# A change to a kernel

A Trainium2 kernel in raw Bass. Each change is traced through the code before it is run; then its result is given, and at the end why.

## The inputs

From the reference program:

~~~python
kernel_name = 'mk_audio_tower_d1_tok_audfeat256_r4_3b5fea'
~~~

The reference program's inputs, by name, type and shape:

~~~text
x: float32 [4, 750, 128]
L0_tok_kernel: float32 [3, 128, 64]
L0_tok_bias: float32 [64]
L0_tok_beta: float32 [64]
L0_tok_moving_mean: float32 [64]
L0_tok_moving_var: float32 [64]
L0_attn_Wqkv: float32 [64, 1536]
L0_attn_bqkv: float32 [1536]
L0_attn_W0: float32 [512, 64]
L0_attn_b0: float32 [64]
L0_ffn_w1s: float32 [255, 64]
L0_ffn_b1s: float32 [255]
L0_ffn_w2s: float32 [255, 64, 64]
L0_ffn_b2s: float32 [255, 64]
~~~

## The kernel

This version passes the check below. Parts that the changes do not touch are left out, as marked.

~~~python
from contextlib import ExitStack
import numpy as np
import concourse.bass as bass
from concourse import mybir
B, NIN, CIN = 4, 750, 128
TAPS, D = 3, 64
N = NIN - TAPS + 1
H = 8
NPAIR = H // 2
DEPTH = 8
NODES = 2 ** DEPTH - 1
LEAVES = 2 ** (DEPTH - 1)
P = 128
NT = -(-N // P)
START = [min(t * P, N - P) for t in range(NT)]
DUP = NT * P - N
TT = B * NT
XP = 125
XB = NIN // XP
T = B * N
NP3 = 250
QN = 3 * NP3
PAD = QN + 2
XW = T + 2
G = 32
OVG = 96
STAT = LEAVES * G
SLOTS = STAT + OVG * G
ST_TILES, OV_TILES = STAT // P, OVG * G // P
F_TILES = ST_TILES + OV_TILES
C_ONE, C_W, C_H, C_ID = D, D + 1, D + 1 + DEPTH, 2 * D + 1 + DEPTH
# ... lines 32 to 39 stand in the diff
    ALU = mybir.AluOpType
    ACT = mybir.ActivationFunctionType
    X = mybir.AxisListType.X
    ctx = ExitStack()
    with ctx:
        def sb(name, shape, dt=f32):
# ... lines 46 to 58 stand in the diff
        k32 = sb("k32", [P, 2, PAD])
        qk = sb("qk", [P, NT * P])
        vT = sb("vT", [P, 8, PAD])
        avT = sb("avT", [P, NPAIR, NT * P])
        xrow = sb("xrow", [P, TT, RW])
        xT2 = sb("xT2", [D + 1, NT * P])
        lm = sb("lm", [P, 2, NT, 256])
        L, M = lm[:, 0], lm[:, 1]
        ML = sb("ML", [P, NT, 256])
        gt = sb("gt", [P, NT, LEAVES])
        m7 = sb("m7", [P, TT, LEAVES], bf16)
        run = sb("run", [P, NT + 1, LEAVES], bf16)
        xin = lm[0:XP].rearrange("p a t n -> p (a t n)")[:, 0:B * XB * CIN].rearrange(
            "p (j c) -> p j c", c=CIN)
        sgn = avT[0:XP].rearrange("p j n -> p (j n)")[:, 0:B * XB * CIN // 2].bitcast(bf16).rearrange(
            "p (j c) -> p j c", c=CIN)
        wst = vT[:].rearrange("p j n -> p (j n)")[:, 0:3 * H * D]
# ... lines 76 to 79 left out
        kk = sb("kk", [P, TAPS, D])
# ... lines 81 to 90 left out
        w1T = sb("w1T", [D + 1, 256])
        idf = sb("idf", [P, P])
        idb = sb("idb", [P, P], bf16)
        idh = sb("idh", [P, P], f16)
        tri = sb("tri", [P, P], bf16)
# ... lines 96 to 102 stand in the diff
        dg = sb("dg", [P, 2, NPAIR, 2 * NT])
        at = sb("at", [P, 2, NPAIR, 2 * NT])
        ath = sb("ath", [P, 2, NPAIR, 2 * NT], f16)
        ln1 = sb("ln1", [P, 4, NT])
        ln2 = sb("ln2", [P, 4, NT])
        lg = sb("lg", [P, TT, DEPTH])
        rank = sb("rank", [P, TT])
        leaf = sb("leaf", [P, TT])
        sc = sb("sc", [P, 4, TT])
        slot = sb("slot", [P, TT], i32)
# ... lines 113 to 146 stand in the diff
            "x_hi", "x_lo", "xhat_T", "xhat_copied", "wq_split", "bn_ready", "kq_ready", "w1_T", "w1_copied",
            "h_plus_b0")]
        (s_uf, s_ue, s_score, s_max, s_exp, s_qc, s_kc, s_lo, s_prod, s_av) = [sem(n) for n in (
            "unit_filled", "unit_emptied", "scores", "maxima", "exps", "qk_hi_q", "qk_hi_k", "qk_lo", "qk_prod",
            "av_ready")]
        s_xin = [sem(f"x_in{b}") for b in range(B)]
        s_xsr = [sem(f"rows_in{r}") for r in range(NX)]
        s_outr = [sem(f"out_written{r}") for r in range(NO)]
        s_st = [sem(f"stacks_in{r}") for r in range(3)]
        (s_ex1, s_ex2, s_at, s_h2, s_c2, s_ss2, s_xh2, s_ml, s_lg, s_m7, s_rk, s_gelu) = [sem(n) for n in (
            "diag_shifted", "diag_exp", "at_ready", "h2_ready", "ln2_squares", "ln2_sumsq", "xhat2_ready",
            "masked_logits", "path_logits", "leaf_masks", "ranks", "gelu_done")]
# ... lines 159 to 167 stand in the diff
            def link(ins):
                n[0] += 1
                ins.then_inc(s, 1)
                engine.wait_ge(s, n[0])
            return link
# ... lines 173 to 187 left out
        unit_no = {k: n for n, k in enumerate(units)}
        def diag_unit(w):
            return unit_no[("v", w + 1, 0) if w + 1 < NU else ("d", w, 0)]
        def routing(b, eng, ops, link):
# ... lines 192 to 195 left out
            link(ops.tensor_scalar(gt[:, :, 0:LEAVES - 1], L[:, :, 0:LEAVES - 1], 0.0, None, ALU.is_gt))
# ... lines 197 to 204 left out
            ops.tensor_tensor(ML[:, :, 0:NODES], M[:, :, 0:NODES], L[:, :, 0:NODES], ALU.mult).then_inc(s_ml, 1)
            t0 = b * NT
            link(ops.tensor_tensor(m7[:, t0:t0 + NT, :], M[:, :, LEAVES - 1:NODES],
                                   valid[:].unsqueeze(2).to_broadcast([P, NT, LEAVES]), ALU.mult))
            if b >= 1:
                link(ops.tensor_tensor(run[:, 0, :], run[:, NT, :], ones[:], ALU.mult))
            for j in range(NT):
                link(ops.tensor_tensor(run[:, j + 1, :], run[:, j, :], m7[:, t0 + j, :], ALU.add))
# ... lines 213 to 215 left out
        def _(sp):
            xv = x.rearrange("b (j p) c -> p (b j) c", p=XP)
            for b in range(B):
                sp.dma_start(xin[:, b * XB:(b + 1) * XB, :], xv[:, b * XB:(b + 1) * XB, :]).then_inc(s_xin[b], 16)
                if b == 0:
                    sp.dma_start(kk[:], k_tok.rearrange("t c o -> c t o")).then_inc(s_par, 16)
                    for n, v in enumerate((bias, beta, mean, var, b0)):
                        sp.dma_start(par[:, n, :], v.partition_broadcast(P)).then_inc(s_par, 16)
            sp.dma_start(wst[0:D, :], Wqkv).then_inc(s_w, 16)
            sp.dma_start(wst[D:P, :], Wqkv).then_inc(s_w, 16)
            for a in range(2):
                sp.dma_start(bqn[a * D:(a + 1) * D], bqkv.rearrange("(g d h) -> d g h", g=3, d=D)).then_inc(s_bq, 16)
            w0v = W0.rearrange("(d j a) o -> a d j o", j=NPAIR, a=2)
            for a in range(2):
                sp.dma_start(w0p[a * D:(a + 1) * D, :, :], w0v[a]).then_inc(s_w0, 16)
            sp.dma_start(w1n[:, 0, :], w1s[0:P, :]).then_inc(s_w1, 16)
            sp.dma_start(w1n[0:NODES - P, 1, :], w1s[P:NODES, :]).then_inc(s_w1, 16)
            sp.dma_start(w1T[D:D + 1, 0:NODES], b1s.unsqueeze(0)).then_inc(s_b1, 16)
# ... lines 234 to 247 stand in the diff
                if w >= 3:
                    sp.wait_ge(s_score, 2 * NT * (w - 2))
                for a in range(2):
                    src = slice(a * D, (a + 1) * D)
                    for half_ in range(2):
                        dst = slice(half_ * D, (half_ + 1) * D)
# ... lines 254 to 271 stand in the diff
                if k >= NX:
                    for t in range(4 * (k - NX), 4 * (k - NX) + 4):
                        sp.wait_ge(s_outr[t % NO], 16 * (t // NO + 1))
                sp.dma_start(xs[:, k % NX], rv[:, 4 * k:4 * k + 4, :]).then_inc(s_xsr[k % NX], 16)
            for k in range(ST_TILES // 4):
                load_rows(k)
            sp.wait_ge(s_goff, 1)
            groups = sp.value_load(nact[0:1, 0:1], min_val=0, max_val=OVG)
            for k in range(ST_TILES // 4, F_TILES // 4):
                with sp.If(groups > 4 * (4 * k - ST_TILES)):
                    load_rows(k)
            for k in range(ST_TILES - NO, ST_TILES):
                sp.wait_ge(s_outr[k % NO], 16 * (k // NO + 1))
            for k in range(ST_TILES, F_TILES):
                with sp.If(groups > 4 * (k - ST_TILES)):
                    sp.wait_ge(s_outr[k % NO], 16 * (k // NO + 1))
        @block.gpsimd
        def _(pool):
            gp = nc.gpsimd
            link = chain(pool, ps_)
            gp.memset(half[:], -0.5)
            gp.memset(ones[:], 1.0)
            gp.memset(xrow[:], 0.0)
# ... lines 295 to 301 stand in the diff
            link(gp.affine_select(out=idf[:], in_=idf[:], compare_op=ALU.not_equal, fill=1.0, base=0,
                                  pattern=[[-1, P]], channel_multiplier=1))
            link(gp.memset(sel[0:D, 0:1], 1.0))
# ... lines 305 to 320 stand in the diff
                             pattern=[[1, P]], channel_multiplier=-1)
            link(gp.affine_select(out=tri[:], in_=tri[:], compare_op=ALU.is_gt, fill=0.0, base=0,
                                  pattern=[[1, P]], channel_multiplier=-1))
            gp.iota(giota[:], pattern=[[1, OVG]], base=0, channel_multiplier=0, allow_small_or_imprecise_dtypes=True)
            for lv in range(DEPTH - 1):
                gp.memset(pw2[:, lv:lv + 1], float(2 ** (DEPTH - 2 - lv)))
            link(gp.memset(xrow[:, 0, C_ID:C_ID + 1].bitcast(i32), BIG))
            link(gp.memset(w1T[D:D + 1, NODES:256], 0.0))
            pool.sem_inc(s_id, 1)
            pool.wait_ge(s_par, 16 * 6)
            link(gp.tensor_scalar(bnA[:], par[:, 3, :], BN_EPS, 1.0, ALU.add, ALU.mult))
            link(gp.tensor_tensor(bnA[:], bnA[:], half[:], ALU.pow))
            link(gp.tensor_tensor(bnC[:], par[:, 0, :], par[:, 2, :], ALU.subtract))
            link(gp.tensor_tensor(bnC[:], bnC[:], bnA[:], ALU.mult))
            link(gp.tensor_tensor(bnC[:], bnC[:], par[:, 1, :], ALU.add))
            gp.tensor_scalar(bnA[:], bnA[:], 4.0, 0.0, ALU.mult, ALU.add).then_inc(s_bn, 1)
            pool.wait_ge(s_fill, 16)
            for t in range(TT):
                b, j = divmod(t, NT)
                gp.iota(xrow[:, t, C_ID:C_ID + 1].bitcast(i32), pattern=[[0, 1]], base=b * N + START[j],
                        channel_multiplier=1)
            link(gp.memset(xrow[:, :, C_ONE:C_ONE + 1], 1.0))
            for b in range(B):
                bt = slice(b * NT, (b + 1) * NT)
                pool.wait_ge(s_sum, b + 1)
                link(gp.tensor_scalar(ln1[:, 2, :], ln1[:, 1, :], 1.0 / D, LN_EPS, ALU.mult, ALU.add))
# ... lines 347 to 349 left out
                gp.tensor_tensor(xrow[:, bt, C_H:C_ID], xrow[:, bt, C_H:C_ID],
                                 par[:, 4:5, :].to_broadcast([P, NT, D]), ALU.add).then_inc(s_hb, 1)
            def qk_lo(w):
# ... lines 353 to 359 left out
                gp.tensor_tensor(qk[:, 0:N], q32[:, c, 0:N], k32[:, c, 0:N], ALU.mult).then_inc(s_prod, 1)
            def ln2_squares(b):
                pool.wait_ge(s_h2, b + 1)
                bt = slice(b * NT, (b + 1) * NT)
                link(gp.tensor_scalar(ln2[:, 2, :], ln2[:, 0, :], -1.0 / D, 0.0, ALU.mult, ALU.add))
                link(gp.tensor_tensor(cent[:], xrow[:, bt, C_H:C_ID],
                                      ln2[:, 2, :].unsqueeze(2).to_broadcast([P, NT, D]), ALU.add))
                gp.tensor_tensor(sq[:], cent[:], cent[:], ALU.mult).then_inc(s_c2, 1)
            def ln2_x(b):
                pool.wait_ge(s_ss2, b + 1)
                bt = slice(b * NT, (b + 1) * NT)
                link(gp.tensor_scalar(ln2[:, 2, :], ln2[:, 1, :], 1.0 / D, LN_EPS, ALU.mult, ALU.add))
                link(gp.tensor_tensor(ln2[:, 3, :], ln2[:, 2, :], half[:, 0:NT], ALU.pow))
                gp.tensor_tensor(xrow[:, bt, 0:D], cent[:],
                                 ln2[:, 3, :].unsqueeze(2).to_broadcast([P, NT, D]), ALU.mult).then_inc(s_xh2, 1)
# ... lines 375 to 386 left out
            pool.wait_ge(s_gelu, 1)
            for t in range(TT):
                gp.indirect_dma_start(rows, bass.IndirectOffsetOnAxis(slot[:, t:t + 1].bitcast(u32), 0),
                                      xrow[:, t, :], None, bounds_check=SLOTS - 1,
                                      oob_is_err=False).then_inc(s_seg, 16)
# ... lines 392 to 401 stand in the diff
                gp.indirect_dma_start(outf, bass.IndirectOffsetOnAxis(ids.bitcast(u32), 0), yo[:, k % NO, :], None,
# ... lines 403 to 411 stand in the diff
        @block.tensor
        def _(pe):
            mm = nc.tensor.matmul
            pe.wait_ge(s_id, 1)
            pe.wait_ge(s_w1, 32)
            nc.tensor.transpose(U[0:D, 0:P], w1n[:, 0, :], idf[:])
            nc.tensor.transpose(U[0:D, P:NODES], w1n[0:NODES - P, 1, :],
                                idf[0:NODES - P, 0:NODES - P]).then_inc(s_w1p, 1)
            def x_blocks(b):
# ... lines 421 to 423 left out
                xp = S[0][:, 512 * (b % 2):512 * (b % 2) + 384].bitcast(bf16).rearrange("p (j n) -> p j n", j=XB)
                for j in range(XB):
                    last = nc.tensor.transpose(xp[:, j, 0:XP], sgn[:, b * XB + j, :], idb[0:XP, 0:XP])
                last.then_inc(s_xtp, 1)
            def conv(b):
# ... lines 429 to 432 left out
                for j in range(NT):
                    o = 512 * (b % 2) + j * D
                    for k in range(TAPS):
                        last = mm(S[1][:, o:o + D], xT[:, b % 2, START[j] + k:START[j] + k + P], kq[:, k, :],
                                  start=(k == 0), stop=(k == TAPS - 1))
                last.then_inc(s_cv, 1)
            def xhat_T(b):
# ... lines 440 to 443 left out
                for j in range(NT):
                    last = nc.tensor.transpose(xp[:, j * P:(j + 1) * P], xhl[:, j].rearrange("p a d -> p (a d)"),
                                               idh[:])
                last.then_inc(s_xhp, 1)
# ... lines 448 to 454 left out
            def fill(unit):
                if unit_no[unit]:
                    pe.wait_ge(s_ue, unit_no[unit])
            def project(kind, w):
                b, j = divmod(w, NPAIR)
                fill((kind, w, 0))
                base = "qkv".index(kind) * T + b * N
                for s in range(3):
                    r0, g = divmod(base + s, 3)
                    for a in range(2):
                        last = mm(U[:, 256 * s:256 * s + NP3], wq[:, a, g * H * D + j * P:g * H * D + (j + 1) * P],
                                  xhT[:, r0:r0 + NP3], start=(a == 0), stop=(a == 1))
                if kind == "v" and w >= 1:
                    last = diagonal(w - 1)
                last.then_inc(s_uf, 1)
            def diagonal(w):
                pe.wait_ge(s_prod, w + 1)
                for t in range(NT):
                    last = mm(U[:, U_D + t:U_D + t + NT + 1:NT], qk[:, START[t]:START[t] + P], sel[:],
                              start=True, stop=True)
                return last
            def broadcast(b, j):
# ... lines 477 to 479 left out
                for t in range(NT):
                    for a in range(2):
                        for hd in range(2):
                            i = hd * NT + t
                            last = mm(U[hd * D:(hd + 1) * D, t * P:(t + 1) * P],
                                      ath[:, a, j, i:i + 1].to_broadcast([P, D]), idh[:],
                                      start=(a == 0), stop=(a == 1))
                last.then_inc(s_uf, 1)
            def out_proj(b):
                if b == 0:
                    pe.wait_ge(s_w0, 32)
                pe.wait_ge(s_av, NPAIR * (b + 1))
                fill(("o", b, 0))
                for t in range(NT):
                    for j in range(NPAIR):
                        last = mm(U[:, t * D:(t + 1) * D], avT[:, j, t * P:(t + 1) * P], w0p[:, j, :],
                                  start=(j == 0), stop=(j == NPAIR - 1))
                last.then_inc(s_uf, 1)
            def x2_T(b):
                pe.wait_ge(s_xh2, b + 1)
                fill(("t", b, 0))
                for t in range(NT):
                    last = nc.tensor.transpose(U[0:D + 1, t * P:(t + 1) * P], xrow[:, b * NT + t, 0:D + 1], idf[:])
                last.then_inc(s_uf, 1)
            def logits(b, n):
                fill(("l", b, n))
                if n == 0:
                    pe.wait_ge(s_w1c, 1)
                    pe.wait_ge(s_b1, 16)
                for t in range(3):
                    last = mm(U[:, t * 256:(t + 1) * 256], xT2[:, (3 * n + t) * P:(3 * n + t + 1) * P], w1T[:],
                              start=True, stop=True)
                last.then_inc(s_uf, 1)
            def ranks(b):
                pe.wait_ge(s_m7, b + 1)
                fill(("r", b, 0))
                for t in range(NT):
                    mm(U[:, t * P:(t + 1) * P], tri[:], m7[:, b * NT + t, :], start=True, stop=False)
                    last = mm(U[:, t * P:(t + 1) * P], ones[:], run[:, t, :], start=False, stop=True)
                last.then_inc(s_uf, 1)
# ... lines 520 to 534 left out
            def scores(u, i):
# ... lines 536 to 541 left out
                for a in range(2):
                    for c0, c1 in ((0, 512), (512, N)):
                        last = mm(S[n % 3][:, c0:c1], kst[:, u % 3, a, hd, START[t]:START[t] + P],
                                  qst[:, u % 3, hd, c0:c1], start=(a == 0), stop=(a == 1))
                last.then_inc(s_score, 1)
# ... lines 547 to 552 left out
            for u in range(NU + NPAIR):
                for i in range(2 * NT):
# ... lines 555 to 558 left out
                    if i == 5 and u + AHEAD == NU:
                        fill(("d", NU - 1, 0))
# ... lines 561 to 563 left out
            pe.wait_ge(s_m7, B)
            pe.wait_ge(s_ue, len(units))
            mm(U[:, 0:1], run[:, NT, :], ones[:, 0:1], start=True, stop=True).then_inc(s_cnt, 1)
            pe.wait_ge(s_og, 1)
            mm(U[:, 128:256], og[:].to_broadcast([P, P]), tri[:], start=True, stop=True)
# ... lines 569 to 628 stand in the diff
            act.wait_ge(s_w1p, 1)
            sc_.copy(w1T[0:D, 0:NODES], U[0:D, 0:NODES])
            act.wait_ge(s_id, 1)
            sc_.mul(w1T[0:D, NODES:256], idf[0:D, 0:1], 0.0).then_inc(s_w1c, 1)
            def x_copy(b):
# ... lines 634 to 636 left out
                xp = S[0][:, 512 * (b % 2):512 * (b % 2) + 384].bitcast(bf16).rearrange("p (j n) -> p j n", j=XB)
                sc_.copy(xT[:, b % 2, :].rearrange("p (j n) -> p j n", j=XB), xp[:, :, 0:XP]).then_inc(s_xtc, 1)
            x_copy(0)
            x_copy(1)
            for b in range(B):
# ... lines 642 to 644 left out
                sc_.copy(xhl[:, :, 0, :], sq[:]).then_inc(s_hi, 1)
# ... lines 646 to 648 left out
                xp = S[2][:, 512 * (b % 2):512 * (b % 2) + 384].bitcast(f16)
                sc_.copy(xhT[:, b * N:b * N + START[-1]], xp[:, 0:START[-1]])
                sc_.copy(xhT[:, b * N + START[-1]:(b + 1) * N], xp[:, (NT - 1) * P:]).then_inc(s_xhT, 1)
            def diag_copy(w):
# ... lines 653 to 655 left out
                return sc_.copy(dg[:, b % 2, j, :], U[:, U_D:U_D + 2 * NT])
            def qkv_out(kind, w):
# ... lines 658 to 665 left out
                dst = {"q": q32[:, w % 2, 0:QN], "k": k32[:, w % 2, 0:QN], "v": vT[:, w % 8, 0:QN]}[kind]
                base = "qkv".index(kind) * T + b * N
                for s in range(3):
                    g = (base + s) % 3
                    bv = (bq8 if kind == "q" else bq)[:, g * NPAIR + j:g * NPAIR + j + 1]
                    last = sc_.activation(dst.rearrange("p (n s) -> p n s", s=3)[:, :, s],
                                          U[:, 256 * s:256 * s + NP3], ACT.Identity, bias=bv,
                                          scale=D ** -0.5 if kind == "q" else 1.0)
                if kind == "v" and w >= 1:
                    last = diag_copy(w - 1)
                last.then_inc(s_ue, 1)
# ... lines 677 to 684 left out
            def diag_exp(b):
                act.wait_ge(s_ex1, b + 1)
                sc_.activation(at[:, b % 2], at[:, b % 2], ACT.Exp).then_inc(s_ex2, 1)
            def extra(u, n):
# ... lines 689 to 692 left out
                if kind == "t":
                    act.wait_ge(s_uf, unit_no[("t", b, 0)] + 1)
                    sc_.copy(xT2[:], U[0:D + 1, 0:NT * P]).then_inc(s_ue, 1)
                elif kind == "l":
# ... lines 697 to 699 left out
                    sc_.copy(L[:, 3 * k:3 * k + 3, :].rearrange("p t n -> p (t n)"),
                             U[:, 0:768]).then_inc(s_ue, 1)
# ... lines 702 to 704 left out
            for u in range(NU + NPAIR):
                for i in range(2 * NT):
# ... lines 707 to 711 left out
                        act.wait_ge(s_uf, unit_no[("d", NU - 1, 0)] + 1)
                        diag_copy(NU - 1).then_inc(s_ue, 1)
                    if i == 2 and u % NPAIR == 0 and u >= NPAIR:
                        diag_exp(u // NPAIR - 1)
                    if i in (6, 8, 10):
# ... lines 717 to 737 stand in the diff
            link = chain(dve, vs)
            def signs(b):
                dve.wait_ge(s_xin[b], 16)
                v.tensor_scalar(sgn[:, b * XB:(b + 1) * XB, :], xin[:, b * XB:(b + 1) * XB, :], 0.0, 0.5,
                                ALU.is_ge, ALU.subtract).then_inc(s_sgn, 1)
            signs(0)
            dve.wait_ge(s_par, 16 * 6)
            v.tensor_scalar(kq[:], kk[:], 0.0, 0.5, ALU.is_ge, ALU.subtract).then_inc(s_kq, 1)
            signs(1)
            for b in range(B):
                bt = slice(b * NT, (b + 1) * NT)
# ... lines 749 to 753 left out
                hv = xrow[:, bt, C_H:C_ID]
                cv = S[1][:, 512 * (b % 2):512 * (b % 2) + NT * D].rearrange("p (t d) -> p t d", t=NT)
                if b == 0:
                    dve.wait_ge(s_fill, 16)
                v.tensor_tensor(hv, cv, bnA[:].unsqueeze(1).to_broadcast([P, NT, D]), ALU.mult).then_inc(s_h, 1)
                dve.wait_ge(s_h, b + 1)
                link(v.tensor_tensor(hv, hv, bnC[:].unsqueeze(1).to_broadcast([P, NT, D]), ALU.add))
                link(v.tensor_reduce(ln1[:, 0, :], hv, X, ALU.add))
                link(v.tensor_scalar(ln1[:, 0, :], ln1[:, 0, :], -1.0 / D, None, ALU.mult))
                link(v.tensor_tensor(cent[:], hv, ln1[:, 0, :].unsqueeze(2).to_broadcast([P, NT, D]), ALU.add))
                if b >= 1:
                    dve.wait_ge(s_xhl, b)
                link(v.tensor_tensor(sq[:], cent[:], cent[:], ALU.mult))
                v.tensor_reduce(ln1[:, 1, :], sq[:], X, ALU.add).then_inc(s_sum, 1)
                dve.wait_ge(s_rs, b + 1)
                v.tensor_tensor(sq[:], cent[:], ln1[:, 3, :].unsqueeze(2).to_broadcast([P, NT, D]),
                                ALU.mult).then_inc(s_xn, 1)
                if b == 0:
                    dve.wait_ge(s_w, 32)
                    for g in range(3):
                        gs = slice(g * H * D, (g + 1) * H * D)
                        src = wst[:, gs].rearrange("p (d h) -> p h d", h=H)
# ... lines 776 to 778 left out
                        last = v.tensor_tensor(lo, src, hi, ALU.subtract)
                    last.then_inc(s_wq, 1)
                    dve.wait_ge(s_bq, 32)
# ... lines 782 to 785 left out
                    v.tensor_scalar(bq8[:], bq[:], D ** -0.5, None, ALU.mult).then_inc(s_bn, 1)
# ... lines 787 to 792 left out
            def maxima(u, i):
# ... lines 794 to 796 left out
                v.tensor_reduce(nm[:, b % 2, j, i:i + 1], S[n % 3][:, 0:N], X, ALU.max, negate=True).then_inc(s_max, 1)
            def diag_weights(b):
# ... lines 799 to 801 left out
                v.tensor_tensor(at[:, b % 2], dg[:, b % 2], nm[:, b % 2], ALU.add).then_inc(s_ex1, 1)
# ... lines 803 to 809 left out
            def extra(u, n):
# ... lines 811 to 815 left out
                if kind == "bc":
# ... lines 817 to 823 left out
                    v.tensor_tensor(avT[:, k, e:], vt[:, c:N], U[:, e:NT * P], ALU.mult).then_inc(s_av, 1)
                    dve.wait_ge(s_av, NPAIR * b + k + 1)
                    dve.sem_inc(s_ue, 1)
                elif kind == "o":
# ... lines 828 to 830 left out
                    v.tensor_tensor(hv, U[:, 0:NT * D].rearrange("p (t d) -> p t d", t=NT), hv,
                                    ALU.add).then_inc(s_ue, 1)
                    dve.wait_ge(s_ue, unit_no[("o", b, 0)] + 1)
                    v.tensor_reduce(ln2[:, 0, :], hv, X, ALU.add).then_inc(s_h2, 1)
                elif kind == "r":
                    dve.wait_ge(s_uf, unit_no[("r", b, 0)] + 1)
                    rm = ML[:, :, 0:LEAVES]
                    v.tensor_tensor(rm, U[:, 0:NT * P].rearrange("p (t n) -> p t n", t=NT), m7[:, bt, :],
                                    ALU.mult).then_inc(s_ue, 1)
                    dve.wait_ge(s_ue, unit_no[("r", b, 0)] + 1)
                    v.tensor_reduce(rank[:, bt], rm, X, ALU.add).then_inc(s_rk, 1)
            def ln2_sumsq(b):
                dve.wait_ge(s_c2, b + 1)
                v.tensor_reduce(ln2[:, 1, :], sq[:], X, ALU.add).then_inc(s_ss2, 1)
            def path_logits(b):
                dve.wait_ge(s_ml, b + 1)
                for lv in range(DEPTH):
                    n = 2 ** lv
                    last = v.tensor_reduce(lg[:, b * NT:(b + 1) * NT, lv], ML[:, :, n - 1:2 * n - 1], X, ALU.add)
                last.then_inc(s_lg, 1)
# ... lines 851 to 878 left out
            link(v.tensor_reduce(leaf[:], lgb, X, ALU.add))
            v.scalar_tensor_tensor(lg[:], lg[:], -1.0, lg[:], ALU.mult, ALU.max).then_inc(s_abs, 1)
            dve.wait_ge(s_cnt, 1)
            link(v.tensor_scalar(ogi[:, 0:1], U[:, 0:1], -1.0, float(G - 1), ALU.add, ALU.max))
            link(v.tensor_scalar(ogi[:, 1:2], ogi[:, 0:1], 5, None, ALU.arith_shift_right))
            v.tensor_copy(og[:], ogi[:, 1:2]).then_inc(s_og, 1)
            dve.wait_ge(s_pre, 1)
            v.tensor_copy(ovb[:], U[:, 128:256])
            link(v.tensor_copy(endg[:, 0:1], U[:, 256:257]))
            v.tensor_scalar(ind[:], giota[:], endg[:, 0:1], None, ALU.is_ge).then_inc(s_ind, 1)
            om = lm[:].rearrange("p a t n -> p (a t n)")[:, 0:TT * LEAVES // 2].bitcast(bf16).rearrange(
                "p (t n) -> p t n", t=TT)
            link(v.tensor_tensor(om, m7[:], ovb[:].unsqueeze(1).to_broadcast([P, TT, LEAVES]), ALU.mult))
            n = LEAVES // 2
            while n >= 16:
                link(v.tensor_tensor(om[:, :, 0:n], om[:, :, 0:n], om[:, :, n:2 * n], ALU.add))
                n //= 2
            link(v.tensor_reduce(sc[:, 0, :], om[:, :, 0:2 * n], X, ALU.add))
            link(v.tensor_scalar(sc[:, 0, :], sc[:, 0, :], float(G), float(STAT - G), ALU.mult, ALU.add))
            link(v.tensor_scalar(leaf[:], leaf[:], float(G), None, ALU.mult))
            link(v.tensor_tensor(sc[:, 0, :], sc[:, 0, :], leaf[:], ALU.subtract))
            link(v.tensor_scalar(sc[:, 1, :], rank[:], float(G), None, ALU.is_ge))
            link(v.tensor_tensor(sc[:, 0, :], sc[:, 0, :], sc[:, 1, :], ALU.mult))
            link(v.tensor_tensor(sc[:, 1, :], leaf[:], rank[:], ALU.add))
            link(v.tensor_tensor(sc[:, 2, :], sc[:, 0, :], sc[:, 1, :], ALU.add))
            link(v.tensor_scalar(sc[:, 3, 0:1], valid[:, NT - 1:NT], -float(BIG), float(BIG), ALU.mult, ALU.add))
            dup = sc[:, 2, :].rearrange("p (b t) -> p b t", b=B)[:, :, NT - 1]
            link(v.tensor_scalar(dup, dup, sc[:, 3, 0:1], None, ALU.add))
            v.tensor_copy(slot[:], sc[:, 2, :]).then_inc(s_slot, 1)
# ... lines 908 to 966 stand in the diff
def kernel(**inputs):
    import concourse.bacc as _bacc
    from concourse import mybir as _mybir
    from concourse.bass_utils import run_bass_kernel_spmd as _run
    nc = _bacc.Bacc("TRN2", target_bir_lowering=False, num_devices=1)
# ... lines 972 to 981 left out
~~~

## The check

Each version is built for the chip and then run in the instruction-level simulator with its race detector on. The run must end, and the outputs must be finite and agree with the reference within bounds. A version can fail by a data race, a semaphore race, a deadlock, NaN or inf, wrong values, a read of memory that it has not written, or a refusal by the build. The simulator fills memory that was never written with NaN and refuses most reads of bytes that still belong to an earlier tile. The race detector takes semaphore waits and drains, with what follows from them, as order. Queue order serves between TensorE's matmuls and transposes, except in the row-tile case below; on another engine it does not order a compute instruction's write after an earlier compute instruction's read, whatever the distance. It also counts as data races, when nothing orders them, two engines on one PSUM bank and 32-partition quadrant, reads included; two matmuls from different row tiles of one tiling mode into one bank and quadrant; and two Pool instructions in which different Q7 cores both read or both write the same 16 partitions, the cores being counted from each operand's start partition. A wait on an engine's compute instruction covers its earlier compute instructions. Most reads of SBUF or PSUM bytes last written under another tensor's name are refused, padding included.

## Change 1, to the kernel above

~~~diff
--- before.py
+++ after.py
@@ -32,8 +32,8 @@
 RW = C_ID + 1
 BIG = 1 << 20
 LN_EPS, BN_EPS = 1e-5, 1e-3
-PT = [42, 10, 2, 0]
-PENT = 170
+T01, T23, T45, T6 = 0, 4, 20, 84
+LOWN = T6 + 64
 def tower(nc, x, k_tok, bias, beta, mean, var, Wqkv, bqkv, W0, b0, w1s, b1s, w2s, b2s, rows, out):
     f32, f16, bf16, i32, u32 = (mybir.dt.float32, mybir.dt.float16, mybir.dt.bfloat16,
                                 mybir.dt.int32, mybir.dt.uint32)
@@ -46,13 +46,13 @@
             return ctx.enter_context(nc.sbuf_tensor(name, shape, dt))
         def sem(name):
             return ctx.enter_context(nc.semaphore(name))
-        wtab = sb("wtab", [P, PENT * D])
+        w7 = sb("w7", [D + 1, LEAVES * D])
         pool_a = sb("pool_a", [P, 13 * PAD])
         st = pool_a[:, 0:6 * 3 * PAD // 2].bitcast(f16).rearrange("p (r a h n) -> p r a h n", r=3, a=3, h=2)
         qst, kst = st[:, :, 0], st[:, :, 1:3]
         hl0 = 6 * 3 * PAD // 2
         hl = pool_a[:, hl0:hl0 + 4 * PAD].bitcast(f16).rearrange("p (r k s n) -> p r k s n", r=2, k=2, s=2)
-        btab = pool_a[0:32, 0:F_TILES * D].rearrange("p (k o) -> p k o", o=D)
+        wlow = pool_a[0:D + 1, 0:(LOWN + 2) * D]
         xhT = sb("xhT", [P, XW], f16)
         wq = sb("wq", [P, 2, 3 * H * D], f16)
         q32 = sb("q32", [P, 2, PAD])
@@ -96,7 +96,6 @@
         tri_i = sb("tri_i", [P, P], bf16)
         ones = sb("ones", [P, P], bf16)
         sel = sb("sel", [P, 2])
-        gmask = sb("gmask", [P, 4])
         valid = sb("valid", [P, NT])
         nm = sb("nm", [P, 2, NPAIR, 2 * NT])
         sm = sb("sm", [P, 2, NPAIR, 2 * NT])
@@ -113,34 +112,33 @@
         pw2 = sb("pw2", [P, DEPTH - 1])
         ogi = sb("ogi", [P, 2], i32)
         og = sb("og", [P, 1], bf16)
-        endg = sb("endg", [P, OV_TILES])
+        endg = sb("endg", [P, 1])
         ovb = sb("ovb", [P, LEAVES], bf16)
         giota = sb("giota", [P, OVG])
-        gmaskp = sb("gmaskp", [32, 4])
-        shift = sb("shift", [32, OV_TILES], i32)
-        lamp = sb("lamp", [32, OVG])
-        oidx = sb("oidx", [32, 2, OV_TILES], i32)
         ind = sb("ind", [P, OVG], bf16)
         lami = sb("lami", [1, OVG], i32)
         act_f = sb("act_f", [1, OVG + 1])
         nact = sb("nact", [1, 1], i32)
         NX = 4
         xs = vT[:].rearrange("p j n -> p (j n)")[:, 0:NX * 4 * RW].rearrange("p (r t c) -> p r t c", r=NX, t=4)
-        ZW = DEPTH * D + 32
         z0 = NX * 4 * RW
-        z = vT[:].rearrange("p j n -> p (j n)")[:, z0:z0 + 3 * ZW].rearrange("p (r c) -> p r c", r=3)
-        zT = avT[:].rearrange("p j n -> p (j n)")[:, 0:3 * 512].rearrange("p (r c) -> p r c", r=3)
-        eT = avT[0:32].rearrange("p j n -> p (j n)")[:, 3 * 512:3 * 640].rearrange("p (r c) -> p r c", r=3)
+        wy = vT[:].rearrange("p j n -> p (j n)")[:, z0:z0 + 2 * DEPTH * D].rearrange("p (r c) -> p r c", r=2)
+        yv = vT[:].rearrange("p j n -> p (j n)")[:, z0 + 2 * DEPTH * D:z0 + 4 * DEPTH * D].rearrange(
+            "p (r c) -> p r c", r=2)
+        xsT = avT[0:D + 1].rearrange("p j n -> p (j n)")[:, 0:3 * 512].rearrange("p (r c) -> p r c", r=3)
         NO = 8
         yo = lm[:].rearrange("p a t n -> p (a t n)")[:, 0:NO * D].rearrange("p (r c) -> p r c", r=NO)
         S = [ctx.enter_context(nc.psum_tensor(f"S{i}", [P, 1024], f32)) for i in range(3)]
         U = ctx.enter_context(nc.psum_tensor("U", [P, 1024], f32))
         U_D = 1000
-        def y_bank(k):
-            return ([S[2], U][k // 2 % 2])[:, 512 * (k % 2):512 * (k % 2) + 512]
-        (s_par, s_w, s_bq, s_w0, s_w1, s_b1, s_tab, s_btab, s_fill, s_id, s_seg) = [
+        NY = 6
+        def y_bank(n):
+            return ([S[1], S[2], U][n // 2 % 3])[:, 512 * (n % 2):512 * (n % 2) + 512]
+        def banks(k):
+            return k + 3 * max(0, k - ST_TILES)
+        (s_par, s_w, s_bq, s_w0, s_w1, s_b1, s_tab, s_low, s_fill, s_id, s_seg) = [
             sem(n) for n in ("params_in", "wqkv_in", "bq_in", "w0_in", "w1_in",
-                             "b1_in", "table_in", "btab_in", "rows_filled", "consts_ready", "scatter_done")]
+                             "b1_in", "table_in", "low_table_in", "rows_filled", "consts_ready", "scatter_done")]
         (s_sgn, s_xtp, s_xtc, s_cv, s_h, s_sum, s_rs, s_xn, s_hi, s_xhl, s_xhp, s_xhT, s_wq, s_bn, s_kq, s_w1p,
          s_w1c, s_hb) = [sem(n) for n in (
             "signs", "x_blocks_T", "x_blocks_copied", "conv_done", "h_ready", "ln_sums", "ln_rstd", "ln_x",
@@ -159,9 +157,8 @@
         (s_cnt, s_og, s_pre, s_ind, s_lam, s_goff, s_slot, s_abs, s_ovb) = [sem(n) for n in (
             "leaf_counts", "leaf_groups", "group_prefix", "group_index", "group_leaf", "group_offsets", "slots",
             "abs_logits", "ovb")]
-        (s_z, s_zp, s_zc, s_y, s_yo) = [sem(n) for n in (
-            "z_ready", "z_T", "zT_copied", "y_ready", "rows_out")]
-        s_ob = [sem(f"overflow_bias_in{k}") for k in range(OV_TILES)]
+        (s_xp, s_xc, s_y, s_yv, s_wy, s_yo) = [sem(n) for n in (
+            "xs_T", "xsT_copied", "y_ready", "y_moved", "weighted", "rows_out")]
         vs, ps_, as_ = sem("vector_step"), sem("pool_step"), sem("scalar_step")
         def chain(engine, s):
             n = [0]
@@ -234,14 +231,10 @@
             sp.wait_ge(s_id, 1)
             sp.dma_start(rows.rearrange("(t p) c -> p t c", p=P),
                          xrow[:, 0:1, :].to_broadcast([P, F_TILES, RW])).then_inc(s_fill, 16)
-            tv = wtab[:].rearrange("p (e o) -> p e o", o=D)
             wv = w2s.rearrange("n d o -> d n o")
-            for i, lv in enumerate((6, 4, 2, 0)):
-                n = 2 ** lv
-                dst = tv[0:D, PT[i]:PT[i] + 2 * n, :].rearrange("p (e r) o -> p e r o", r=2)
-                for r in range(2):
-                    sp.dma_start(dst[:, :, r, :], wv[:, n - 1:2 * n - 1, :]).then_inc(s_tab, 16)
-                sp.dma_start(tv[D:P, PT[i]:PT[i] + 2 * n, :], wv[:, 2 * n - 1:4 * n - 1, :]).then_inc(s_tab, 16)
+            sp.dma_start(w7[0:D, :].rearrange("p (n o) -> p n o", o=D), wv[:, LEAVES - 1:, :]).then_inc(s_tab, 16)
+            sp.dma_start(w7[D:D + 1, :].rearrange("p (n o) -> p n o", o=D),
+                         b2s[LEAVES - 1:, :].unsqueeze(0)).then_inc(s_tab, 16)
             for w in range(NU):
                 r, c = w % 3, w % 2
                 sp.wait_ge(s_lo, 2 * w + 2)
@@ -254,18 +247,16 @@
                         sp.dma_start(qst[dst, r, a, 0:QN], hl[src, c, 0, half_, 0:QN]).then_inc(s_st[r], 16)
                         sp.dma_start(kst[dst, r, :, a, 0:QN], hl[src, c, 1, :, 0:QN]).then_inc(s_st[r], 16)
             sp.wait_ge(s_score, 2 * NT * NU)
-            for g in range(4):
-                for lv in range(DEPTH):
-                    row = btab[g * 8 + lv:g * 8 + lv + 1, 0:ST_TILES, :]
-                    first = 2 ** lv - 1
-                    if lv <= 5:
-                        n, rep = 2 ** lv, ST_TILES // 2 ** lv
-                        src = b2s[first:first + n, :].unsqueeze(0).unsqueeze(2).to_broadcast([1, n, rep, D])
-                        row = row.rearrange("p (n r) o -> p n r o", r=rep)
-                    else:
-                        m = 2 ** (lv - 5)
-                        src = b2s[first:first + m * ST_TILES, :].rearrange("(a k m) o -> m a k o", a=1, m=m)[g * m // 4]
-                    sp.dma_start(row, src).then_inc(s_btab, 16)
+            tv = wlow.rearrange("p (e o) -> p e o", o=D)
+            bv = b2s.unsqueeze(0)
+            for rows_, src in ((slice(0, D), wv), (slice(D, D + 1), bv)):
+                for lv, e0 in ((0, T01), (2, T23), (4, T45)):
+                    n = 2 ** lv
+                    dst = tv[rows_, e0:e0 + 4 * n, :].rearrange("p (e c s) o -> p e c s o", c=2, s=2)
+                    for c in range(2):
+                        sp.dma_start(dst[:, :, c, 0, :], src[:, n - 1:2 * n - 1, :]).then_inc(s_low, 16)
+                        sp.dma_start(dst[:, :, c, 1, :], src[:, 2 * n - 1 + c:4 * n - 1:2, :]).then_inc(s_low, 16)
+                sp.dma_start(tv[rows_, T6:T6 + 64, :], src[:, 63:127, :]).then_inc(s_low, 16)
             rv = rows.rearrange("(t p) c -> p t c", p=P)
             sp.wait_ge(s_seg, 16 * TT)
             def load_rows(k):
@@ -295,7 +286,6 @@
             gp.memset(xhT[:, T:XW], 0.0)
             gp.memset(run[:, 0, :], 0.0)
             gp.memset(sel[:], 0.0)
-            gp.memset(gmask[:], 1.0)
             gp.memset(valid[:], 1.0)
             gp.memset(idf[:], 0.0)
             link(gp.memset(tri[:], 1.0))
@@ -305,16 +295,6 @@
             link(gp.memset(sel[D:P, 1:2], 1.0))
             gp.affine_select(out=valid[:, NT - 1:NT], in_=valid[:, NT - 1:NT], compare_op=ALU.is_ge, fill=0.0,
                              base=-DUP, pattern=[[0, 1]], channel_multiplier=1)
-            link(gp.affine_select(out=gmask[:], in_=gmask[:], compare_op=ALU.is_ge, fill=0.0, base=0,
-                                  pattern=[[-G, 4]], channel_multiplier=1))
-            link(gp.affine_select(out=gmask[:], in_=gmask[:], compare_op=ALU.is_ge, fill=0.0, base=G - 1,
-                                  pattern=[[G, 4]], channel_multiplier=-1))
-            link(gp.memset(gmaskp[:], 1.0))
-            link(gp.affine_select(out=gmaskp[:], in_=gmaskp[:], compare_op=ALU.is_ge, fill=0.0, base=0,
-                                  pattern=[[-8, 4]], channel_multiplier=1))
-            link(gp.affine_select(out=gmaskp[:], in_=gmaskp[:], compare_op=ALU.is_ge, fill=0.0, base=7,
-                                  pattern=[[8, 4]], channel_multiplier=-1))
-            link(gp.iota(shift[:], pattern=[[0, OV_TILES]], base=0, channel_multiplier=1))
             gp.tensor_copy(idb[:], idf[:])
             gp.tensor_copy(idh[:], idf[:])
             gp.affine_select(out=tri_i[:], in_=tri[:], compare_op=ALU.is_ge, fill=0.0, base=0,
@@ -392,10 +372,6 @@
             outf = out.rearrange("b n o -> (b n) o")
             pool.wait_ge(s_goff, 1)
             groups = pool.value_load(nact[0:1, 0:1], min_val=0, max_val=OVG)
-            def overflow_bias(kk):
-                gp.indirect_dma_start(btab[:, ST_TILES + kk, :], None, b2s,
-                                      bass.IndirectOffsetOnAxis(oidx[:, 0, kk:kk + 1].bitcast(u32), 0),
-                                      bounds_check=NODES - 1, oob_is_err=False).then_inc(s_ob[kk], 16)
             def rows_out(k):
                 pool.wait_ge(s_yo, k + 1)
                 ids = xs[:, (k // 4) % NX, k % 4, C_ID:C_ID + 1]
@@ -403,9 +379,6 @@
                                       bounds_check=T - 1, oob_is_err=False).then_inc(s_outr[k % NO], 16)
             for k in range(ST_TILES):
                 rows_out(k)
-                if k < OV_TILES:
-                    with pool.If(groups > 4 * k):
-                        overflow_bias(k)
             for k in range(ST_TILES, F_TILES):
                 with pool.If(groups > 4 * (k - ST_TILES)):
                     rows_out(k)
@@ -569,60 +542,69 @@
             mm(U[:, 256:257], tri_i[:], og[:], start=True, stop=True).then_inc(s_pre, 1)
             pe.wait_ge(s_ind, 1)
             mm(U[0:32, 512:512 + OVG], ones[:, 0:32], ind[:], start=True, stop=True).then_inc(s_lam, 1)
-            tv = wtab[:].rearrange("p (e o) -> p e o", o=D)
-            pe.wait_ge(s_tab, 16 * 12)
-            pe.wait_ge(s_btab, 16 * 32)
-            def z_T(k):
-                pe.wait_ge(s_z, k + 1)
-                if k >= 2:
-                    pe.wait_ge(s_zc, k - 1)
-                zp = S[0][:, 512 * (k % 2):512 * (k % 2) + 512]
-                ep = S[1][0:32, 512 * (k % 2):512 * (k % 2) + P]
-                for i in range(4):
-                    nc.tensor.transpose(zp[:, i * P:(i + 1) * P], z[:, k % 3, i * P:(i + 1) * P], idf[:])
-                nc.tensor.transpose(ep, z[:, k % 3, 512:ZW], idf[:]).then_inc(s_zp, 1)
+            tv = wlow.rearrange("p (e o) -> p e o", o=D)
+            pe.wait_ge(s_tab, 16 * 2)
+            pe.wait_ge(s_low, 16 * 26)
+            def xs_T(m):
+                pe.wait_ge(s_xsr[m % NX], 16 * (m // NX + 1))
+                if m >= 2:
+                    pe.wait_ge(s_xc, m - 1)
+                for t in range(4):
+                    last = nc.tensor.transpose(S[0][0:D + 1, 512 * (m % 2) + t * P:512 * (m % 2) + (t + 1) * P],
+                                               xs[:, m % NX, t, 0:D + 1], idf[:])
+                last.then_inc(s_xp, 1)
+            def tile_ready(k):
+                if k % 4 == 0:
+                    pe.wait_ge(s_xc, k // 4 + 1)
+            def bank_ready(n):
+                if n >= ST_TILES + NY:
+                    pe.wait_ge(s_yv, n - NY - ST_TILES + 1)
+                elif n >= NY:
+                    pe.wait_ge(s_wy, n - NY + 1)
             def tile_products(k):
-                pe.wait_ge(s_zc, k + 1)
-                if k >= 4:
-                    pe.wait_ge(s_yo, k - 3)
-                y = y_bank(k)[:, 0:D]
-                for i, e in enumerate((PT[3] + k // 16, PT[2] + k // 4, PT[1] + k)):
-                    mm(y, zT[:, k % 3, i * P:(i + 1) * P], tv[:, e, :], start=(i == 0), stop=False)
-                mm(y, eT[:, k % 3, :], btab[:, k, :], start=False, stop=False)
+                tile_ready(k)
+                bank_ready(k)
+                y = y_bank(k).rearrange("p (l o) -> p l o", o=D)
+                xk = xsT[:, k // 4 % 3, (k % 4) * P:(k % 4 + 1) * P]
+                for l, e in ((0, T01 + 2 * (k // 16)), (2, T23 + 2 * (k // 4)), (4, T45 + 2 * k)):
+                    mm(y[:, l:l + 2, :], xk, tv[:, e:e + 2, :], start=True, stop=True)
+                for g in range(2):
+                    gs = slice(2 * G * g, 2 * G * (g + 1))
+                    mm(y[gs, 6, :], xk[:, gs], tv[:, T6 + 2 * k + g, :], start=True, stop=True)
                 for g in range(4):
-                    last = mm(y[g * G:(g + 1) * G, :], zT[:, k % 3, 3 * P + g * G:3 * P + (g + 1) * G],
-                              tv[:, PT[0] + 4 * k + g, :], start=False, stop=True)
+                    gs = slice(G * g, G * (g + 1))
+                    last = mm(y[gs, 7, :], xk[:, gs], w7[:, (4 * k + g) * D:(4 * k + g + 1) * D],
+                              start=True, stop=True)
                 last.then_inc(s_y, 1)
             def overflow_products(k):
                 kk = k - ST_TILES
                 leaves = [nc.tensor.value_load(lami[0:1, 4 * kk + g:4 * kk + g + 1], min_val=0,
                                                max_val=LEAVES - 1) for g in range(4)]
-                pe.wait_ge(s_zc, k + 1)
-                pe.wait_ge(s_yo, k - 3)
-                pe.wait_ge(s_ob[kk], 16)
-                y = y_bank(k)
-                mm(y[:, 4 * D:5 * D], eT[:, k % 3, :], btab[:, k, :], start=True, stop=True)
+                tile_ready(k)
+                xk = xsT[:, k // 4 % 3, (k % 4) * P:(k % 4 + 1) * P]
                 for g in range(4):
-                    for i in range(4):
-                        e = (leaves[g] >> (6 - 2 * i)) * D + PT[3 - i] * D
-                        last = mm(y[0:G, g * D:(g + 1) * D], zT[:, k % 3, i * P + g * G:i * P + (g + 1) * G],
-                                  wtab[:, bass.ds(e, D)], start=(i == 0), stop=(i == 3))
-                last.then_inc(s_y, 1)
-            z_T(0)
-            for k in range(ST_TILES - 1):
-                z_T(k + 1)
+                    bank_ready(banks(k) + g)
+                    y = y_bank(banks(k) + g)[0:G, :]
+                    xg = xk[:, G * g:G * (g + 1)]
+                    for l, sh, e in ((0, 6, T01), (2, 4, T23), (4, 2, T45)):
+                        mm(y[:, l * D:(l + 2) * D], xg,
+                           wlow[:, bass.ds((leaves[g] >> sh) * (2 * D) + e * D, 2 * D)], start=True, stop=True)
+                    mm(y[:, 6 * D:7 * D], xg, wlow[:, bass.ds((leaves[g] >> 1) * D + T6 * D, D)],
+                       start=True, stop=True)
+                    mm(y[:, 7 * D:8 * D], xg, w7[:, bass.ds(leaves[g] * D, D)],
+                       start=True, stop=True).then_inc(s_y, 1)
+            xs_T(0)
+            for k in range(ST_TILES):
+                if k % 4 == 0 and k + 4 < ST_TILES:
+                    xs_T(k // 4 + 1)
                 tile_products(k)
             pe.wait_ge(s_goff, 1)
             groups = pe.value_load(nact[0:1, 0:1], min_val=0, max_val=OVG)
-            for k in range(ST_TILES - 1, F_TILES):
-                if k + 1 < F_TILES:
-                    with pe.If(groups > 4 * (k + 1 - ST_TILES)):
-                        z_T(k + 1)
-                if k < ST_TILES:
-                    tile_products(k)
-                else:
-                    with pe.If(groups > 4 * (k - ST_TILES)):
-                        overflow_products(k)
+            for k in range(ST_TILES, F_TILES):
+                with pe.If(groups > 4 * (k - ST_TILES)):
+                    if k % 4 == 0:
+                        xs_T(k // 4)
+                    overflow_products(k)
         @block.scalar
         def _(act):
             sc_ = nc.scalar
@@ -717,21 +699,24 @@
                         extra(u, (i - 6) // 2)
             act.wait_ge(s_abs, 1)
             sc_.activation(xrow[:, :, C_W:C_H], lg[:], ACT.Gelu).then_inc(s_gelu, 1)
-            def z_copy(k):
-                act.wait_ge(s_zp, k + 1)
-                if k >= 3:
-                    act.wait_ge(s_y, k - 2)
-                zp = S[0][:, 512 * (k % 2):512 * (k % 2) + 512]
-                ep = S[1][0:32, 512 * (k % 2):512 * (k % 2) + P]
-                sc_.copy(zT[:, k % 3, :], zp)
-                sc_.copy(eT[:, k % 3, :], ep).then_inc(s_zc, 1)
-            for k in range(ST_TILES):
-                z_copy(k)
+            def xs_copy(m):
+                act.wait_ge(s_xp, m + 1)
+                if m >= 3:
+                    act.wait_ge(s_y, banks(4 * (m - 2)))
+                sc_.copy(xsT[:, m % 3, :], S[0][0:D + 1, 512 * (m % 2):512 * (m % 2) + 512]).then_inc(s_xc, 1)
+            for m in range(ST_TILES // 4):
+                xs_copy(m)
             act.wait_ge(s_goff, 1)
             groups = act.value_load(nact[0:1, 0:1], min_val=0, max_val=OVG)
             for k in range(ST_TILES, F_TILES):
                 with act.If(groups > 4 * (k - ST_TILES)):
-                    z_copy(k)
+                    if k % 4 == 0:
+                        xs_copy(k // 4)
+                    if k >= ST_TILES + 2:
+                        act.wait_ge(s_wy, k - 1)
+                    for g in range(4):
+                        act.wait_ge(s_y, banks(k) + g + 1)
+                        sc_.copy(yv[g * G:(g + 1) * G, k % 2, :], y_bank(banks(k) + g)[0:G, :]).then_inc(s_yv, 1)
         @block.vector
         def _(dve):
             v = nc.vector
@@ -908,59 +893,36 @@
             dve.wait_ge(s_lam, 1)
             link(v.tensor_scalar(act_f[:, 0:OVG], U[0:1, 512:512 + OVG], float(LEAVES), None, ALU.is_lt))
             link(v.tensor_reduce(act_f[:, OVG:OVG + 1], act_f[:, 0:OVG], X, ALU.add))
-            v.tensor_copy(nact[:], act_f[:, OVG:OVG + 1])
-            link(v.tensor_scalar(lamp[:], U[0:32, 512:512 + OVG], float(LEAVES - 1), None, ALU.min))
-            v.tensor_copy(lami[:], lamp[0:1, :])
-            lk = lamp[:].rearrange("p (k g) -> p k g", g=4)
-            link(v.tensor_scalar(shift[:], shift[:], DEPTH - 1, None, ALU.bitwise_and))
-            link(v.tensor_scalar(shift[:], shift[:], -1.0, float(DEPTH - 1), ALU.mult, ALU.add))
-            link(v.tensor_tensor(lk, lk, gmaskp[:].unsqueeze(1).to_broadcast([32, OV_TILES, 4]), ALU.mult))
-            link(v.tensor_reduce(endg[0:32, 0:OV_TILES], lk, X, ALU.add))
-            link(v.tensor_scalar(oidx[:, 1, :], endg[0:32, 0:OV_TILES], float(LEAVES), None, ALU.add))
-            link(v.tensor_tensor(oidx[:, 1, :], oidx[:, 1, :], shift[:], ALU.arith_shift_right))
-            v.tensor_scalar(oidx[:, 0, :], oidx[:, 1, :], -1.0, None, ALU.add).then_inc(s_goff, 1)
-            def make_z(k):
+            link(v.tensor_copy(nact[:], act_f[:, OVG:OVG + 1]))
+            v.tensor_scalar(lami[:], U[0:1, 512:512 + OVG], float(LEAVES - 1), None, ALU.min).then_inc(s_goff, 1)
+            def tile_out(k):
+                xk = xs[:, (k // 4) % NX, k % 4, :]
+                wk = xk[:, C_W:C_H]
+                if k < ST_TILES:
+                    y = y_bank(k)
+                    dve.wait_ge(s_y, k + 1)
+                else:
+                    y = yv[:, k % 2, :]
+                    dve.wait_ge(s_yv, 4 * (k - ST_TILES + 1))
+                v.tensor_tensor(wy[:, k % 2].rearrange("p (l o) -> p l o", o=D), y.rearrange("p (l o) -> p l o", o=D),
+                                wk.unsqueeze(2).to_broadcast([P, DEPTH, D]), ALU.mult).then_inc(s_wy, 1)
+                if k >= NO:
+                    dve.wait_ge(s_outr[k % NO], 16 * (k // NO))
+                dve.wait_ge(s_wy, k + 1)
+                o = yo[:, k % NO, :]
+                link(v.tensor_reduce(o, wy[:, k % 2].rearrange("p (l o) -> p o l", o=D), X, ALU.add))
+                v.tensor_tensor(o, o, xk[:, C_H:C_ID], ALU.add).then_inc(s_yo, 1)
+            for k in range(ST_TILES):
                 if k % 4 == 0:
                     dve.wait_ge(s_xsr[k // 4 % NX], 16 * (k // 4 // NX + 1))
-                if k >= 3:
-                    dve.wait_ge(s_zp, k - 2)
-                xk = xs[:, (k // 4) % NX, k % 4, :]
-                wk = xk[:, C_W:C_H]
-                v.tensor_tensor(z[:, k % 3, 0:DEPTH * D].rearrange("p (l d) -> p l d", l=DEPTH),
-                                xk[:, 0:D].unsqueeze(1).to_broadcast([P, DEPTH, D]),
-                                wk.unsqueeze(2).to_broadcast([P, DEPTH, D]), ALU.mult)
-                v.tensor_tensor(z[:, k % 3, DEPTH * D:ZW].rearrange("p (g l) -> p g l", g=4),
-                                wk.unsqueeze(1).to_broadcast([P, 4, DEPTH]),
-                                gmask[:].unsqueeze(2).to_broadcast([P, 4, DEPTH]), ALU.mult).then_inc(s_z, 1)
-            def tile_out(k):
-                dve.wait_ge(s_y, k + 1)
-                if k >= NO:
-                    dve.wait_ge(s_outr[k % NO], 16 * (k // NO))
-                xk = xs[:, (k // 4) % NX, k % 4, C_H:C_ID]
-                o, y = yo[:, k % NO, :], y_bank(k)
-                if k < ST_TILES:
-                    v.tensor_tensor(o, y[:, 0:D], xk, ALU.add).then_inc(s_yo, 1)
-                else:
-                    link(v.tensor_tensor(o, y[:, 4 * D:5 * D], xk, ALU.add))
-                    for g in range(4):
-                        gs = slice(g * G, (g + 1) * G)
-                        last = v.tensor_tensor(o[gs, :], y[0:G, g * D:(g + 1) * D], o[gs, :], ALU.add)
-                    last.then_inc(s_yo, 1)
+                tile_out(k)
             dve.wait_ge(s_goff, 1)
             groups = dve.value_load(nact[0:1, 0:1], min_val=0, max_val=OVG)
-            make_z(0)
-            make_z(1)
-            for k in range(F_TILES):
-                if k + 2 < ST_TILES:
-                    make_z(k + 2)
-                elif k + 2 < F_TILES:
-                    with dve.If(groups > 4 * (k + 2 - ST_TILES)):
-                        make_z(k + 2)
-                if k < ST_TILES:
+            for k in range(ST_TILES, F_TILES):
+                with dve.If(groups > 4 * (k - ST_TILES)):
+                    if k % 4 == 0:
+                        dve.wait_ge(s_xsr[k // 4 % NX], 16 * (k // 4 // NX + 1))
                     tile_out(k)
-                else:
-                    with dve.If(groups > 4 * (k - ST_TILES)):
-                        tile_out(k)
 _INS = ["x", "L0_tok_kernel", "L0_tok_bias", "L0_tok_beta", "L0_tok_moving_mean", "L0_tok_moving_var",
         "L0_attn_Wqkv", "L0_attn_bqkv", "L0_attn_W0", "L0_attn_b0", "L0_ffn_w1s", "L0_ffn_b1s",
         "L0_ffn_w2s", "L0_ffn_b2s"]
~~~

### Trace

1. Hunks in order.
- Constants: `PT`, `PENT` go; `T01, T23, T45, T6 = 0, 4, 20, 84`, `LOWN = 148`.
- SBUF: `wtab` becomes `w7` [65, 8192]; `btab` becomes `wlow`, a view of `pool_a`; `gmask`, `gmaskp`, `shift`, `lamp`, `oidx` go; `endg` shrinks.
- Views: `wy`, `yv` in `vT`; `xsT` in `avT`. PSUM: `y_bank(n)` rotates over S[1], S[2], U (six banks); `banks(k)` numbers them.
- Semaphores: `s_low`, `s_xp`, `s_xc`, `s_yv`, `s_wy` arrive; `s_btab`, `s_z`, `s_zp`, `s_zc`, `s_ob` go.
- SP: new table loads. Pool: mask setup and overflow bias gathers removed.
- PE: `xs_T`, `tile_products`, `overflow_products` without `z`.
- ACT: `xs_copy`, and a move of overflow banks to `yv`.
- DVE: `make_z` removed, index arithmetic removed, `tile_out` weights and sums levels.

2. Space and views. D=64, C_W=65, C_H=73, C_ID=137, RW=138, ST_TILES=32, OV_TILES=24, F_TILES=56. `vT` has 8*752=6016 words per partition; `xs` takes 2208, `wy` and `yv` 1024 each, ending at 4256. `avT` has 4*768=3072; `xsT` needs 1536. `wlow` needs 150*64=9600 of 13*752=9776. `w7` takes 8192 words where `wtab` took 10880, so SBUF use falls. Fits.

3. Table loads. For lv=0, n=1: entries 0..3. lv=2, n=4: entries 4..19. lv=4, n=16: entries 20..83. Level 6: 84..147. The step-2 source `2n-1+c:4n-1:2` has n rows for c=0 and for c=1 (n=4: 7,9,11,13 and 8,10,12,14). Counts: per row group 3*2*2+1=13 loads, twice gives 26, matching `pe.wait_ge(s_low, 16 * 26)`. `s_tab` has two loads, matching 16*2. Do the writes to `pool_a` meet readers of the stacks? `sp.wait_ge(s_score, 2 * NT * NU)` precedes them, and scores themselves need the stack loads that read `hl`. Closed.

4. Table indices. Pair entry for (e,c) lies at e0+4e+2c. For tile k the leaves are 4k..4k+3: leaf>>6=k//16, leaf>>4=k//4, leaf>>2=k. k=31: T01+2, T23+14=18, T45+62=82 with its partner 83. Level 6 uses 84+2k+g, last 147; level 7 uses leaf 4k+g, last 127. The overflow offsets shift by 6, 4, 2, 1 with the same strides. The bias comes from `C_ONE`=64, the 65th row, which `gp.memset(xrow[:, :, C_ONE:C_ONE + 1], 1.0)` sets; filler rows carry zeros and an out-of-bounds id. The sum of w_l*(x.W_l+b_l) equals the old one.

5. Matmul legality. `xs_T` gives [65,128] outputs, four in one 2 KiB bank. `xk` is [65,128], outputs of levels 0 to 5 are two columns blocks of 64 each, those of levels 6 and 7 one, so 8*64=512 words fill one bank. Group outputs start at 0/64 for M=64 and 0/32/64/96 for M=32. Every product is `start=True` and none accumulates, so cleared written bits, per the Trainium skill's PSUM page, lose nothing. All use rows from 0 with K=65, one row tile. Closed. In `tile_out` only `y` is in PSUM, one PSUM tensor input. In the overflow move ACT goes from partitions 0:32 to g*32, an allowed start.

6. `xsT` and S[0] reuse. `xs_T(2)` waits `s_xc` >= 1, so bank 0 has been copied. `xs_copy(3)` waits `s_y` >= banks(4)=4, tiles 0..3 done. `xs_copy(11)` waits banks(36)=48: 32 static plus 16 for tiles 32..35. Right.

7. y bank reuse. Static n=6 waits `s_wy` >= 1 (tile 0 read). n=31 waits 26. Overflow n=37 waits `s_wy` >= 32; n=38 waits `s_yv` >= 1, bank 32 moved. `banks(33)=36`; ACT waits `s_y` >= banks(k)+g+1, the 33rd increment for bank 32. `yv` slot at k=34: ACT waits `s_wy` >= 33, tile 32 read. DVE waits `s_yv` >= 4 at k=32. Counts agree.

8. Deadlock? `xs_T(4)` is issued at k=12 and needs load 4, which needs tiles 0..3 out. Those need only products 0..3, issued earlier. `xs_T(7)` at k=24 needs tiles 12..15. Overflow m=8 needs tiles 16..19. No cycle. `load_rows` overwrites `xs` only after `s_outr`, which follows `s_yo`, `s_y` and thus the transposes.

9. First use of each y bank: n=0..5 has no wait in `bank_ready`. Banks 0..3 are S[1], S[2]; 4 and 5 are U's halves. Who last read U? DVE reads `U[:, 128:256]` and `U[:, 256:257]` before `v.tensor_copy(slot[:], sc[:, 2, :]).then_inc(s_slot, 1)`. The slots feed the scatters, `s_seg` gates `load_rows(0)`, and `xs_T(0)` waits `s_xsr[0]`. So for half 0 of U there is an order.

10. Half 1 of U: PE writes `mm(U[0:32, 512:512 + OVG], ...)`, incrementing `s_lam`. DVE reads it in `v.tensor_scalar(act_f[:, 0:OVG], U[0:1, 512:512 + OVG], ...)` and again in `v.tensor_scalar(lami[:], U[0:1, 512:512 + OVG], ...).then_inc(s_goff, 1)`. Both come after the `slot` copy in DVE's program, so the `s_slot` path does not cover them. Is there another edge to PE's tile 5, whose `y_bank(5)` is `U[:, 512:1024]`?
- `tile_ready(4)` waits `s_xc` >= 2: ACT copies 0 and 1, waiting only `s_xp`.
- `bank_ready(5)`: 5 < 6, no wait.
- `xs_T(0)`, `(1)`, `(2)` wait `s_xsr` of loads 0..2 and `s_xc`; loads 0..3 skip the `s_outr` wait (`k >= NX`), and SP waits `s_goff` only after all eight static loads.
- PE waits `s_goff` only after the 32-tile loop; ACT waits it after its static copies.
- Pool's printed `s_goff` wait follows the scatters. Its lines 375 to 386 are left out; they are unchanged, and nothing printed shows a `s_goff` wait there.
So PE's write to U bank 1, partitions 0..127, has no order after DVE's reads of partition 0 in that bank.

11. Did the old version have an edge? Its `z_T(0)` waited `s_z`, incremented by `make_z(0)`, which DVE issued after waiting `s_goff`. That edge left with `make_z`. The first `s_wy` wait is at n=6, one tile too late for bank 5. Columns also overlap: 512..607 are levels 0 and 1 of tile 5. The Trainium skill's PSUM page also makes a TensorE write against a VectorE read in one bank and quadrant a collision.

12. Remaining places: `wy[k%2]` is rewritten after the linked reduce of tile k-2. `yo` slot k%8 waits `s_outr` from k=8. `nact` is linked before `s_goff`. `lami` is covered by `s_goff`. None fails.

13. Weighing: arithmetic, counts and space hold. The one fault is the missing order between DVE's `act_f`/`lami` reads of `U[0:1, 512:608]` and PE's `tile_products(5)`. In time the reads would probably finish first, behind several DMAs, so values would likely be right, but between two engines the detector counts only semaphore waits and drains, with what follows from them, as order. The forecast is a data race on U's second bank.

Verdict before the run: it fails with a data race (chance of passing: 8 in 100).

### Result

The version failed with a data race.

~~~text
PsumBankConflict: PSUM bank conflict (core 0): PE WRITE(U) and the earlier DVE READ(U) both use PSUM bank 7, partitions 0-31, and nothing orders them: the earlier instruction is DVE instruction #428 and engine PE is only synchronized with DVE instructions through #424.
Prior Instruction I-11641 : DVE TensorScalarPtr wait:S[vector_step]>=79 out=[dt.int32@lami_set:[[96, 1], [1, 96]]] in=[dt.float32@U_set+512:[[1024, 1], [1, 96]], 127] op0=AluOpType.min reverse0=False op1=AluOpType.bypass reverse1=False apply_transpose=False is_tensor_scalar_addr=False is_scalar_tensor_tensor=False is_tensor_tensor_scan=False negate_second_output=False  update:S[group_offsets]++1
Current Instruction I-3564 :  PE Matmult out=[dt.float32@U_set+512:[[1024, 128], [1, 128]]] in=[dt.float32@pool_a_set:[[9776, 65], [1, 128]], dt.float32@avT_set+640:[[3072, 65], [1, 128]]] start_tensor_calc=True stop_tensor_calc=True tile_size=(128, 128) tile_position=(0, 0) 
~~~

## Trying a fix

Steps 9 to 11 found this fault. Bank 7 is `U[:, 512:1024]`, written by `tile_products(5)`; DVE #428 is the `lami` read that raises `group_offsets`, while PE is ordered only through #424. PE needs `s_goff` before that first write.

~~~diff
--- before.py
+++ after.py
@@ -594,4 +594,5 @@
                     mm(y[:, 7 * D:8 * D], xg, w7[:, bass.ds(leaves[g] * D, D)],
                        start=True, stop=True).then_inc(s_y, 1)
+            pe.wait_ge(s_goff, 1)
             xs_T(0)
             for k in range(ST_TILES):
~~~

The wait covers DVE's `lami` instruction and the earlier `act_f` read, so both precede every expert matmul. It adds no cycle: DVE reaches `s_goff` after `s_lam`, which PE has already issued, and before any `tile_out`. Counts and space stay the same. The remaining risk is a fault hidden behind this one, chiefly in the overflow branch's register offsets or bank counts; recounting those found none. Chance of passing: 85 in 100.

The patched version passed the check.

The run confirms that `pe.wait_ge(s_goff, 1)` before `xs_T(0)` supplies the missing order, and that no further fault stops the check; the patched version was not run on a chip. The patch cures the fault. It gives up the overlap of the first transposes and tiles 0 to 4 with DVE's last index instructions. The older `pe.wait_ge(s_goff, 1)` after the static loop is now redundant and could go.

## Why change 1 failed

The deciding rule is the check's: two engines on one PSUM bank and quadrant need an order between them. The Trainium skill's PSUM page agrees. Before the change, `make_z(0)` followed DVE's `s_goff` wait and `z_T(0)` waited for `s_z`. A chip would be harmed only if the accesses met or PE came first; the DMAs in between make that unlikely, but nothing rules it out.

The trace in hindsight. The forecast was right. Step 10 decided it, and step 11 named the lost edge. One detail in step 11 is inexact: "512..607 are levels 0 and 1 of tile 5". Levels 0 and 1 fill 512..639; the 96 columns cover level 0 and the first half of level 1, so the overlap stands. Steps 9 and 10 rested in part on left-out lines, for the wait on the slots and for the absence of an `s_goff` wait before the scatters. The message bears out both: PE is synchronized through #424 and not #428. The patched version, which only adds a wait, shows that the counts, space and deadlock steps hide nothing that fails the check.

To carry over. When a change removes a stage whose semaphore also carried order, or changes which PSUM banks are used when, take each bank's first use and find the order that covers the last access to that bank, read or write, by another engine. Here the older rotation already used this bank, at tile 3, and only the order through `s_z` kept it safe.
